# A change to a kernel

A Trainium2 kernel in raw Bass. Each change is traced through the code before it is run; then its result is given, and at the end why.

## The inputs

From the reference program:

~~~python
kernel_name = 'mk_prb_d2_jaxref_r8_bd7df1'
~~~

The reference program's inputs, by name, type and shape:

~~~text
L0_attn_x: float32 [8, 256, 128]
L0_attn_Wq: float32 [128, 128]
L0_attn_bq: float32 [128]
L0_attn_Wk: float32 [128, 128]
L0_attn_bk: float32 [128]
L0_attn_Wv: float32 [128, 128]
L0_attn_bv: float32 [128]
L0_attn_Wo: float32 [128, 128]
L0_attn_bo: float32 [128]
L0_ffn_Wr: float32 [128, 8]
L0_ffn_W1: float32 [8, 128, 512]
L0_ffn_b1: float32 [8, 512]
L0_ffn_W2: float32 [8, 512, 128]
L0_ffn_b2: float32 [8, 128]
L1_attn_Wq: float32 [128, 128]
L1_attn_bq: float32 [128]
L1_attn_Wk: float32 [128, 32]
L1_attn_bk: float32 [32]
L1_attn_Wv: float32 [128, 32]
L1_attn_bv: float32 [32]
L1_attn_Wo: float32 [128, 128]
L1_attn_bo: float32 [128]
L1_ffn_ln_scale: float32 [128]
L1_ffn_ln_bias: float32 [128]
L1_ffn_router_w: float32 [8, 128]
L1_ffn_router_b: float32 [8]
L1_ffn_up_w: float32 [8, 512, 128]
L1_ffn_up_b: float32 [8, 512]
L1_ffn_down_w: float32 [8, 128, 512]
L1_ffn_down_b: float32 [8, 128]
~~~

## The kernel

This version passes the check below. Parts that the changes do not touch are left out, as marked.

~~~python
from contextlib import ExitStack
import numpy as np
import concourse.bass as bass
from concourse import mybir
F32 = mybir.dt.float32
F32R = mybir.dt.float32r
BF16 = mybir.dt.bfloat16
U32 = mybir.dt.uint32
ALU = mybir.AluOpType
ACT = mybir.ActivationFunctionType
AX = mybir.AxisListType
P = 128
NB, T, C = 8, 256, 128
NT = NB * T // P
TPB = T // P
NH, HD = 16, 8
NKV = 4
E0, H0 = 8, 512
CAP = int(T / E0 * 1.25)
# ... lines 20 to 22 left out
HC = H0 // P
EPS = 1e-5
I32 = mybir.dt.int32
NTILE = (NT * P * 2 - E1) // P + E1
NROW = NTILE * P
GRP = 4
NGRP = (NTILE + GRP - 1) // GRP
SCALE = float(HD) ** -0.5
# ... lines 31 to 36 stand in the diff
CO_ID, CO_MASK, CO_TRI, CO_ONE = 0, P, 2 * P, 3 * P
CO_C, CO_S = 4 * P, 4 * P + T
CO_I8 = 4 * P + 2 * T
CO_IN = CO_I8 + E0
CO_SEL = CO_IN + CAP
CO_THR = CO_SEL + 4
CO_PRE = CO_THR + NT
CO_J = CO_PRE + E1 * E1
# ... lines 45 to 54 left out
def constants(w):
# ... lines 56 to 61 left out
    inv = (np.float32(1.0) / np.float32(10000.0) ** (np.arange(0, HD, 2, dtype=np.float32) / np.float32(HD))).astype(np.float32)
    ang = (np.arange(T, dtype=np.float32)[None, :] * inv[:, None]).astype(np.float32)
    cos, sin = np.cos(ang).astype(np.float32), np.sin(ang).astype(np.float32)
    for row in range(P):
        i = row % HD
        a, b = (cos, sin) if i < HD // 2 else (sin, cos)
        t[row, CO_C:CO_C + T] = a[i % (HD // 2)]
        t[row, CO_S:CO_S + T] = b[i % (HD // 2)]
# ... lines 70 to 79 left out
    for a in range(2):
        t[:, CO_BQ + 2 + a] = halves(w["L1_attn_bq"], a)
        t[0:NKV * HD, CO_BQ + 4 + a] = halves(w["L1_attn_bk"], a)
# ... lines 83 to 91 left out
def halves(x, a):
    x = x.reshape(x.shape[:-1] + (-1, 1, HD // 2, 2))[..., a]
# ... lines 94 to 109 left out
def attention_plan():
    plan = []
    for t in range(2 * NB + 3):
        a, b, c, d = (divmod(x, NB) if 0 <= x < 2 * NB else None for x in (t, t - 1, t - 2, t - 3))
        g, e = (x if 0 <= x < NB else None for x in (t - 3, t - 4))
        def add(kind, batch, *rest):
            if batch is not None:
                plan.append((kind, *batch, *rest))
# ... lines 118 to 123 left out
        for u in range(12):
# ... lines 125 to 143 left out
            if t in (1, 2) and u % 3 == 2:
                ffn0("dsm", 4 * (t - 1) + u // 3)
                ffn0("dse", 4 * (t - 1) + u // 3)
            if t in (10, 11) and u % 3 == 0:
                plan.append(("ew", 4 * (t - 10) + u // 3))
            if u == 0:
                add("pv", d, 3)
            if u == 1:
# ... lines 152 to 158 stand in the diff
                add("vev", a)
                add("otr", d)
                add("norm", d)
                if t == 0:
                    plan += [("lg",), ("route",)]
            if t == NB + 4 and u in (0, 1):
                plan.append(("r1" + "cd"[u],))
            if t == NB + 4 and u == 3:
# ... lines 167 to 173 left out
            at = 12 * (t - NB - 4) + u
            if 5 <= at < 47 and (at - 5) % 4 < 3:
                plan.append(("scat", 3 * ((at - 5) // 4) + (at - 5) % 4))
            if at in YC_AT:
                plan.append(("yc", YC_AT.index(at)))
# ... lines 179 to 182 left out
            if u == 5:
                add("ott", d)
# ... lines 185 to 191 left out
            if u == 8:
                add("res", d)
                add("pv", c, 0)
                ffn0("gt", g, 0)
                ffn0("gte", g, 0)
            if u == 9:
                add("pv", c, 1)
                layer1("px", e)
# ... lines 200 to 206 stand in the diff
        if t == FFN_AFTER:
            plan.append(("ffn",))
        if t == MOE_AFTER:
            plan.append(("moe",))
    return plan
def nat_unit(v):
    return (0, range(2 * v, 2 * v + 2)) if v < 2 else (1, range(v - 2, v - 1))
UP_BANKS, TURN_BANKS, DOWN_BANKS = ("N0", "N1", "S0"), ("M0", "S1"), ("P0", "M1")
FFN_BANKS = "N0 N1 S0 S1 M0 M1".split()
MOE_BANKS = UP_BANKS + TURN_BANKS + DOWN_BANKS
def bank_uses(item):
    kind = item[0]
    if kind == "xt":
        return [("N0 N1 S0 S1".split()[item[1] % 4], item)]
    if kind == "lg":
        return [("P0", item)]
    if kind == "cum":
        return [("P1", item)]
    if kind == "rcon":
        return [("M0", item)]
    if kind == "nat":
        return [(f"N{item[3] % 2}", item)]
# ... lines 229 to 237 stand in the diff
        return [("P1", item)]
    if kind == "qk":
        return [("M1", item)] if item[1] == 0 else [("M1", item), ("M0", item)]
    if kind == "val":
        return [("M0", item)]
    if kind == "mxt":
        return [("M1", item)]
    if kind == "dsm":
        return [("M0", item)]
    if kind == "gt":
        return [("M1" if item[3] == 0 else "M0", item)]
    if kind in ("py", "po", "px", "pl"):
        return [(f"M{item[2] % 2}", item)]
    if kind == "rank":
        return [("M0", item)]
# ... lines 253 to 257 left out
INPUTS = [
# ... lines 259 to 265 left out
def build(nc, w, table, wp_d, moe_d, b2_d, out):
    ctx = ExitStack()
    with ctx:
        def sb(name, shape, dt=F32):
            return ctx.enter_context(nc.sbuf_tensor(name, shape, dt))
# ... lines 271 to 278 left out
        K = sb("consts", [P, NCONST])
        ident, ones = K[:, CO_ID:CO_ID + P], K[:, CO_ONE:CO_ONE + P]
# ... lines 281 to 306 left out
        mhalf = sb("mhalf", [P, NT])
        stats2, mv2 = sb("stats2", [P, NT, 6]), sb("mv2", [P, NT, 2])
        rstd2 = sb("rstd2", [P, NT])
        XQ = sb("XQ", [P, 4, T], F32R)
        ROT = [sb(f"ROT{i}", [P, 4, T]) for i in range(2)]
        with ExitStack() as under:
            STK = [under.enter_context(nc.sbuf_tensor(f"STK{i}", [P, KS + 16, T], F32R)) for i in range(NSTK)]
        EW = sb("EW", [P, NSTK * (KS + 16), T])
# ... lines 315 to 323 stand in the diff
        top = sb("top", [P, NT, 8])
        tix = sb("tix", [P, NT, 8], U32)
        tif = sb("tif", [P, NT, 2])
        oh = sb("oh", [P, NT, 2, E0])
        sel = sb("sel", [P, NT, E0])
        selb = sb("selb", [P, NT + 1, E0], BF16)
        slot = sb("slot", [P, NT, 2], U32)
        home = sb("home", [1, NTILE], I32)
# ... lines 332 to 337 left out
        def late(at, n):
            return LATE[:, at:at + n]
# ... lines 340 to 343 left out
        DM = late(6656, TPB * NSLOT).rearrange("p (q e n) -> p q e n", q=TPB, e=E0)
        GM = late(7296, TPB * NSLOT).rearrange("p (q e n) -> p q e n", q=TPB, e=E0)
# ... lines 346 to 359 left out
        names = "N0 N1 S0 S1 P0 P1 M0 M1".split()
        bank = {n: ctx.enter_context(nc.psum_tensor(f"ps_{n}", [P, 512], F32)) for n in names}
        scr = [[dram(f"scr{L}_{b}", (2, P, 3, T)) for b in range(NB)] for L in range(2)]
        xs, yt = dram("xs", (NROW, C + 1)), dram("yt", (1 + 2 * NT * P + NROW, C))
        scm = [[[dram(f"scm{L}_{b}_{h}", (NH // 2, 2, T)) for h in range(2)] for b in range(NB)] for L in range(2)]
        full = {n: sem(f"full_{n}") for n in names}
        x0_in, x_in, k_in, w_in, wo_in, f_in = (sem(n) for n in ("x0_in", "x_in", "k_in", "w_in", "wo_in", "f_in"))
        const_ok, id_in, mv0_ok, rstd0_ok = sem("const_ok"), sem("id_in"), sem("mv0_ok"), sem("rstd0_ok")
        va_ok, zero_ok, ones_ok = sem("va_ok"), sem("zero_ok"), sem("ones_ok")
# ... lines 369 to 382 left out
        exp_ok, mask_ok, pv_ok = sem("exp_ok"), sem("mask_ok"), sem("pv_ok")
        ocp_ok, on_ok, ont_ok = sem("ocp_ok"), sem("on_ok"), sem("ont_ok")
# ... lines 385 to 405 left out
        def seq(L, b):
            return L * NB + b
        def released(use):
            kind = use[0]
            if kind == "xt":
                return xt0_ok, use[1] + 1
# ... lines 412 to 414 left out
                return y_ok, E0 + 2
            if kind == "rank":
                return cum_ok, 1
            if kind in ("lg", "cum", "rcon"):
                return {"lg": (lg_ok, 1), "cum": (key_ok, 1), "rcon": (rc_ok, 1)}[kind]
            L, b, n = use[1], use[2], seq(use[1], use[2])
            if kind == "nat":
                return nm_ok, 12 * n + use[3] + 1
# ... lines 423 to 431 stand in the diff
                return mlo_ok, 2 * n + use[3] + 1
            if kind == "gt":
                return gt_ok, 2 * b + use[3] + 1
            if kind in ("py", "po", "px", "pl"):
                return {"py": ys_ok, "po": x2_ok, "px": xt_ok, "pl": lg1_ok}[kind], b + 1
            return {"ott": (ont_ok, n + 1), "proj": (x1_ok, n + 1), "val": (val_ok, n + 1), "dsm": (xd_ok, b + 1)}[kind]
        def back(L, b, k):
            n = seq(L, b) - k
            return n // NB, n % NB
        before, filled, last_use, count = {}, {}, {}, dict.fromkeys(names, 0)
        def lay(plan):
            for item in plan:
                for n, use in bank_uses(item):
                    if (n, use) in filled:
                        continue
                    before[n, use] = last_use.get(n)
                    last_use[n] = use
# ... lines 449 to 455 stand in the diff
        lay(prologue + plan)
        def await_free(eng, n, use):
            if before[n, use] is not None:
                eng.wait_ge(*released(before[n, use]))
        def await_full(eng, n, use):
            eng.wait_ge(*filled[n, use])
        x_d = w["L0_attn_x"].rearrange("b (q p) c -> p (b q) c", p=P)
        out_d = out.rearrange("b (q p) c -> p (b q) c", p=P)
        def row(name):
            return w[name].rearrange("(a c) -> a c", a=1)
        def down_rows(name, n):
            return row(name).broadcast_to((P, n))
        block = ctx.enter_context(nc.Block())
        @block.sync
        def _(sp):
# ... lines 471 to 473 left out
            def stack(L, b):
                n, s = seq(L, b), seq(L, b) % NSTK
                rows = P if L == 0 else NKV * HD
                xq = XQ[:].bitcast(F32)
                sp.wait_ge(qlo_ok, n + 1)
                sp.dma_start(scr[L][b][0][:, 0:2, :], xq[:, 0:1, :].broadcast_to((P, 2, T))).then_inc(scr_w, 16)
# ... lines 480 to 483 left out
                if n >= NSTK:
                    await_full(sp, "S1", ("st", *back(L, b, NSTK), 3, 2))
# ... lines 486 to 489 left out
                for r in range(4):
                    rows = slice(24 * r, 24 * r + 24)
                    sp.dma_start(stk[rows, 0:KS, :], scr[L][b][0].rearrange("(r c d) s t -> r (d s) c t", r=4, d=HD)[r])\
                      .then_inc(stk_in[s], 16)
                    if L == 0:
                        sp.dma_start(stk[rows, KS:, :].rearrange("x (c r) t -> x r c t", r=4)[:, r],
                                     scr[L][b][1].rearrange("(r c d) s t -> r (d s) c t", r=4, d=HD)[r])\
                          .then_inc(stk_in[s], 16)
                    else:
                        sp.dma_start(stk[rows, KS + r, :], scr[L][b][1][0:NKV * HD].rearrange("(r d) s t -> r (d s) t", d=HD)[r])\
                          .then_inc(stk_in[s], 16)
            def mrow(L, b, h):
                n = 2 * seq(L, b) + h
                sp.wait_ge(mlo_ok, n + 1)
                sp.dma_start(scm[L][b][h], MS[h][:].bitcast(F32)).then_inc(scm_w[h], 16)
                sp.wait_ge(scm_w[h], 16 * (seq(L, b) + 1))
                for p in range(2):
                    r = 2 * h + p
                    sp.dma_start(STK[seq(L, b) % NSTK][QK_ROWS + 2 * r:QK_ROWS + 2 * r + 2, 0:KS, :].bitcast(F32),
                                 scm[L][b][h].rearrange("(p c) s t -> p s c t", p=2)[p])\
                      .then_inc(m_in[seq(L, b) % NSTK][h], 16)
# ... lines 511 to 549 left out
            at, to = plan.index(("ffn",)), plan.index(("moe",))
            attention(plan[first:at])
            ffn()
            sp.wait_ge(va_ok, NV)
            sp.dma_start(xs.rearrange("(j p) c -> p j c", p=P), zero[:, None, :].broadcast_to((P, NTILE, C + 1))).then_inc(xs_zero, 16)
            attention(plan[at:to])
# ... lines 556 to 563 left out
        def _(pool):
# ... lines 565 to 567 left out
            def rsqrt(tiles, done):
                pool.tensor_scalar(vpe[:, tiles], mv[:, tiles, 1], EPS, 1.0, ALU.add, ALU.mult).then_inc(pstep, 1)
# ... lines 570 to 582 left out
            pool.tensor_tensor(X[:], X[:], bob[0][:, None, :].broadcast_to((P, NT, C)), ALU.add).then_inc(xbo_ok, 1)
            pool.dma_start(B2[:].rearrange("p a c -> p (a c)"), b2_d.broadcast_to((P, NSTK * (KS + 16) * (C // 4)))).then_inc(f_in, 16)
            pool.dma_start(WP[1][:], wp_d[1]).then_inc(f_in, 16)
            pool.dma_start(bvb[1][:, 0:NKV * HD], down_rows("L1_attn_bv", NKV * HD)).then_inc(f_in, 16)
# ... lines 587 to 597 left out
            def gated(b):
                if b > 0:
                    await_full(pool, "M0", ("gt", 0, b - 1, 1))
                pool.wait_ge(dm_ok, NB + b + 1)
                pool.wait_ge(gate_ok, 1)
                pool.tensor_tensor(GM[:], DM[:], gate[:, 2 * b:2 * b + 2, :, None].broadcast_to((P, TPB, E0, CAP)),
                                   ALU.mult).then_inc(gm_ok, 1)
            def norm_a(b):
                s = slice(2 * b, 2 * b + 2)
                pool.wait_ge(mvb_ok, b + 1)
                pool.tensor_scalar(vpe[:, s], mv[:, s, 1], EPS, 1.0, ALU.add, ALU.mult).then_inc(vpea_ok, 1)
                pool.wait_ge(vpea_ok, b + 1)
                pool.tensor_tensor(rstd[:, s], vpe[:, s], mhalf[:, s], ALU.pow).then_inc(rstdb_ok, 1)
            def bias_out(b):
# ... lines 612 to 614 left out
                pool.tensor_tensor(X[:, s, :], X[:, s, :], bob[1][:, None, :].broadcast_to((P, TPB, C)), ALU.add)\
                    .then_inc(ybo_ok, 1)
            def norm_b(b):
                s = slice(2 * b, 2 * b + 2)
                pool.wait_ge(mvc_ok, b + 1)
                pool.tensor_scalar(vpe[:, s], mv2[:, s, 1], EPS, 1.0, ALU.add, ALU.mult).then_inc(vpeb_ok, 1)
                pool.wait_ge(vpeb_ok, b + 1)
                pool.tensor_tensor(rstd2[:, s], vpe[:, s], mhalf[:, s], ALU.pow).then_inc(rstdc_ok, 1)
            def rotate(b):
                n, i = b, b % 2
                pool.wait_ge(rot_ok, n + 1)
                for j, rows in ((0, P), (2, NKV * HD)):
# ... lines 627 to 629 left out
            def scatter(m):
# ... lines 631 to 636 left out
                if m == NT:
                    pool.wait_ge(scat_w, 16 * NT)
                    pool.tensor_scalar(XI[:, :, C], K[:, CO_TOK:CO_TOK + NT], 1.0, 1.0, ALU.add, ALU.mult).then_inc(tok_ok, 1)
# ... lines 640 to 666 left out
        def _(act):
# ... lines 668 to 671 left out
            def ones_rows(i):
                act.activation(STK[i][QK_ROWS:ST_ROWS, KS:, :].rearrange("x (c r) t -> x c r t", r=4),
                               K[QK_ROWS:ST_ROWS, None, CO_SEL:CO_SEL + 4, None].broadcast_to((ST_ROWS - QK_ROWS, 4, 4, T)), ACT.Copy)\
                    .then_inc(ones_ok, 1)
            def copy_xt0(i):
                n = f"{'NNSS'[i]}{i % 2}"
                await_full(act, n, ("xt", i))
                act.activation(XT[:, 512 * i:512 * (i + 1)], bank[n][:], ACT.Copy).then_inc(xt0_ok, 1)
# ... lines 680 to 687 left out
            def high(L, b):
                n, i = seq(L, b), b % 2
                if n >= 1:
                    act.wait_ge(scr_w, 64 * n)
                if L == 0:
                    await_full(act, "M1", ("qk", L, b))
                    act.activation(XQ[:, 0, :], bank["M1"][:, 0:T], ACT.Identity, bias=bcol[:, 0:1])
                    act.activation(XQ[:, 2, :], bank["M1"][:, T:2 * T], ACT.Identity, bias=bcol[:, 1:2])\
                        .then_inc(qhi_ok, 1)
                else:
                    act.wait_ge(rsub_ok, b + 1)
                    act.activation(XQ[:, 0, :], ROT[i][:, 0, :], ACT.Copy)
                    act.activation(XQ[0:32, 2, :], ROT[i][0:32, 2, :], ACT.Copy).then_inc(qhi_ok, 1)
            def exps(L, b, g, r):
                n, u = 4 * seq(L, b) + g, 3 * g + r
                s = f"S{u % 2}"
                if r == 0 and n >= 4:
                    act.wait_ge(pv_ok, n - 3)
                await_full(act, s, ("st", L, b, g, r))
                act.activation(PT[:, g, r, :], bank[s][:], ACT.Exp, scale=SCALE).then_inc(exp_ok, 1)
            def max_high(L, b, h):
                n = 2 * seq(L, b) + h
                if n >= 2:
# ... lines 711 to 723 stand in the diff
                if n >= 1:
                    await_full(act, "P1", ("proj", *back(L, b, 1)))
                act.activation(ONT[:], bank["P0"][:, 0:T], ACT.Copy).then_inc(ont_ok, 1)
            def copy_xd(b):
                await_full(act, "M0", ("dsm", 0, b))
                act.activation(xd[:, b, :, :].rearrange("c e n -> c (e n)"), bank["M0"][:, 0:NSLOT], ACT.Copy)\
                    .then_inc(xd_ok, 1)
            def copy_gt(b, k):
                if k == 0:
                    await_full(act, "M1", ("gt", 0, b, 0))
                    if b >= 2:
                        await_full(act, f"M{b % 2}", ("po", 1, b - 2))
                    n = GCH[0][1] * CAP
                    act.activation(GT[b % 2][0:n, 0:2, :], bank["M1"][0:n, :].rearrange("n (k q) -> n k q", k=2), ACT.Copy)\
                        .then_inc(gt_ok, 1)
                else:
                    await_full(act, "M0", ("gt", 0, b, 1))
                    n = GCH[2][1] * CAP
                    act.activation(GT[b % 2][0:n, 2, :], bank["M0"][0:n, 0:T], ACT.Copy)\
                        .then_inc(gt_ok, 1)
            def copy_ys(b):
                await_full(act, f"M{b % 2}", ("py", 1, b))
                if b >= 1:
                    await_full(act, f"M{(b - 1) % 2}", ("po", 1, b - 1))
                for j, (_, ne) in ((0, GCH[0]), (2, GCH[2])):
                    n, k = ne * CAP, 2 if j == 0 else 1
                    last = act.activation(ys[0:n, j:j + k, :],
                                          bank[f"M{b % 2}"][0:n, P * j:P * (j + k)].rearrange("n (k c) -> n k c", k=k), ACT.Copy)
                last.then_inc(ys_ok, 1)
            def copy_xt(b):
                await_full(act, f"M{b % 2}", ("px", 1, b))
                act.activation(XT[:, T * b:T * (b + 1)], bank[f"M{b % 2}"][:, 0:T], ACT.Copy).then_inc(xt_ok, 1)
            def ffn():
                with act.Fori(0, E0 - 1, 2) as e0:
                    for i in range(2):
                        act.activation(ucol[i][:], b1T[:, bass.ds((e0 + i) * HC, HC)], ACT.Copy).then_inc(ucol_ok, 1)
# ... lines 760 to 765 left out
            def expert_weights(e):
                at = expert_home(e)
                act.dma_start(EW[:, at:at + 4, :].rearrange("p a t -> p (a t)"), moe_d[e]).then_inc(ew_in, 16)
            def moe():
                act.activation(early[:], K[:, 0:1], ACT.Gelu)
                for j in range(NTILE):
# ... lines 772 to 775 left out
                    for m in range(HC):
                        act.activation(E_H[j % 2][:, P * m:P * (m + 1)], bank[UP_BANKS[j % 3]][:, P * m:P * (m + 1)],
# ... lines 778 to 780 left out
            def attention(plan):
                for item in plan:
# ... lines 783 to 796 left out
                    if k == "ocp":
                        copy_o(*item[1:])
# ... lines 799 to 820 left out
        def _(dve):
            chain = [0]
            def link(ins):
                chain[0] += 1
                ins.then_inc(dstep, 1)
                dve.wait_ge(dstep, chain[0])
            for i in range(NV):
                last = dve.memset(VA[i][:], 0.0)
            link(last)
# ... lines 830 to 836 stand in the diff
                link(last)
                for i in tiles:
                    last = dve.bn_aggr(mv[:, i, :], stats[:, i, :])
                last.then_inc(done, 1)
            def standardise(tiles):
                for i in tiles:
                    dve.tensor_scalar(XN[:, i, :], X[:, i, :], mv[:, i, 0:1], rstd[:, i:i + 1], ALU.subtract, ALU.mult)\
                        .then_inc(xn_ok, 1)
            def first_norm():
# ... lines 846 to 856 left out
                for dst, at in ((identb, CO_ID), (maskb, CO_MASK), (trib, CO_TRI), (oneb, CO_ONE)):
                    last = dve.tensor_copy(dst[:], K[:, at:at + P])
# ... lines 859 to 862 left out
            def top2():
                link(dve.tensor_copy(tif[:], tix[:, :, 0:2]))
                for k in range(2):
                    last = dve.tensor_tensor(oh[:, :, k, :], K[:, None, CO_I8:CO_I8 + E0].broadcast_to((P, NT, E0)),
                                             tif[:, :, k:k + 1].broadcast_to((P, NT, E0)), ALU.is_equal)
                link(last)
            def route():
                await_full(dve, "P0", ("lg",))
                dve.tensor_copy(lg[:].rearrange("p a e -> p (a e)"), bank["P0"][:, 0:NT * E0]).then_inc(lg_ok, 1)
# ... lines 872 to 874 left out
                link(last)
                for i in range(NT):
                    last = dve.max_index(tix[:, i, :], top[:, i, :], lg[:, i, :])
                link(last)
                top2()
                link(dve.tensor_tensor(sel[:], oh[:, :, 0, :], oh[:, :, 1, :], ALU.add))
                dve.tensor_copy(selb[:, 0:NT, :], sel[:]).then_inc(sel_ok, 1)
                dve.tensor_tensor(dlt[:], lg[:], top[:, :, 0:1].broadcast_to((P, NT, E0)), ALU.subtract)\
                    .then_inc(exin_ok, 1)
                dve.wait_ge(ex_ok, 1)
                link(dve.tensor_reduce(zs[:], ex[:], AX.X, ALU.add))
                link(dve.reciprocal(rz[:], zs[:]))
                dve.tensor_tensor(gate[:], ex[:], rz[:, :, None].broadcast_to((P, NT, E0)), ALU.mult).then_inc(gate_ok, 1)
            def keys():
                await_full(dve, "P1", ("cum",))
                dve.scalar_tensor_tensor(out=key[:].rearrange("p a e -> p (a e)"), in0=bank["P1"][:, 0:NT * E0],
                                         scalar=1.0, in1=sel[:].rearrange("p a e -> p (a e)"),
                                         op0=ALU.add, op1=ALU.mult).then_inc(key_ok, 1)
                dve.wait_ge(key_ok, 1)
            def row_max(L, b, u):
                n = seq(L, b)
                if u == 0 and n >= 2:
                    await_full(dve, "M1", ("mxt", *back(L, b, 2), 1))
# ... lines 898 to 900 left out
                await_full(dve, s, ("nat", L, b, u))
# ... lines 902 to 904 left out
            def low(L, b):
                n, i = seq(L, b), b % 2
                dve.wait_ge(qhi_ok, n + 1)
                if L == 0:
                    for j in range(2):
                        last = dve.scalar_tensor_tensor(out=XQ[:, 2 * j + 1, :], in0=bank["M1"][:, j * T:(j + 1) * T],
# ... lines 911 to 913 left out
                else:
                    for j, rows in ((0, P), (2, NKV * HD)):
# ... lines 916 to 918 left out
            def rotary(b):
# ... lines 920 to 923 left out
                for j, (n, rows, col) in enumerate((("M1", P, 2), ("M0", NKV * HD, 4))):
                    await_full(dve, n, ("qk", 1, b))
                    for a, tab in ((0, cosr), (1, sinr)):
                        last = dve.scalar_tensor_tensor(out=ROT[i][0:rows, 2 * j + a, :],
                                                        in0=bank[n][0:rows, a * T:(a + 1) * T],
                                                        scalar=bcol[0:rows, col + a:col + a + 1], in1=tab[0:rows, :],
                                                        op0=ALU.add, op1=ALU.mult)
                last.then_inc(rot_ok, 1)
            def values(L, b):
                n = seq(L, b)
                nk = NH if L == 0 else NKV
                await_full(dve, "M0", ("val", L, b))
                if n == 0:
                    dve.wait_ge(va_ok, NV)
# ... lines 938 to 944 stand in the diff
            def max_low(L, b, h):
                n = 2 * seq(L, b) + h
                dve.wait_ge(mhi_ok, n + 1)
                dve.tensor_tensor(MS[h][:, 1, :], bank["M1"][0:NH // 2, 0:T], MS[h][:, 0, :].bitcast(F32), ALU.subtract)\
# ... lines 949 to 962 stand in the diff
                if L == 0:
                    dve.wait_ge(xbo_ok, 1)
                else:
                    dve.wait_ge(ybo_ok, b + 1)
                    yc = sum(1 for x in plan[:plan.index(("res", 1, b))] if x[0] == "yc")
                    if yc > 0:
                        dve.wait_ge(yc_ok, yc)
                dve.tensor_tensor(X[:, 2 * b:2 * b + 2, :], bank["P1"][:, 0:T].rearrange("q (t c) -> q t c", t=2),
                                  X[:, 2 * b:2 * b + 2, :], ALU.add).then_inc(x1_ok, 1)
            def dispatch(b, again):
                if not again and b > 0:
                    await_full(dve, "M0", ("dsm", 0, b - 1))
# ... lines 975 to 978 left out
                for q in range(TPB):
                    last = dve.tensor_tensor(DM[:, q, :, :], K[:, None, CO_IN:CO_IN + CAP].broadcast_to((P, E0, CAP)),
                                             key[:, 2 * b + q, :, None].broadcast_to((P, E0, CAP)), ALU.is_equal)
                last.then_inc(dm_ok, 1)
            def router_constants():
                dve.wait_ge(f_in, 16 * 5)
                dve.tensor_scalar(rwS[:], rw, lns, None, ALU.mult).then_inc(rcin_ok, 1)
                dve.tensor_scalar(rwB[:], rw, lnb, None, ALU.mult).then_inc(rcin_ok, 1)
                await_full(dve, "M0", ("rcon",))
                dve.tensor_copy(rc[:, 0, :], bank["M0"][:, 0:E1])
                dve.tensor_tensor(rc[:, 1, :], bank["M0"][:, E1:2 * E1], rbb[:], ALU.add).then_inc(rc_ok, 1)
            def combine(b):
                s = slice(2 * b, 2 * b + 2)
                await_full(dve, f"M{b % 2}", ("po", 1, b))
# ... lines 993 to 999 left out
                link(last)
# ... lines 1001 to 1003 left out
            def normalise_x(b):
                dve.wait_ge(mvb_ok, b + 1)
                dve.wait_ge(rstdb_ok, b + 1)
                for i in (2 * b, 2 * b + 1):
                    dve.tensor_scalar(XN[:, i, :], X[:, i, :], mv[:, i, 0:1], rstd[:, i:i + 1], ALU.subtract, ALU.mult)\
# ... lines 1009 to 1012 left out
                link(last)
# ... lines 1014 to 1016 left out
            def logits(b):
                s = slice(2 * b, 2 * b + 2)
                def bc(x):
                    return x.broadcast_to((P, TPB, E1))
                await_full(dve, f"M{b % 2}", ("pl", 1, b))
# ... lines 1022 to 1024 left out
                link(dve.tensor_tensor(dlt[:, s, :], bc(mv2[:, s, 0:1]), bc(rc[:, 0:1, :]), ALU.mult))
# ... lines 1026 to 1028 left out
                link(dve.tensor_tensor(dlt[:, s, :], ex[:, s, :], bc(rstd2[:, s, None]), ALU.mult))
                link(dve.tensor_tensor(lg[:, s, :], dlt[:, s, :], bc(rc[:, 1:2, :]), ALU.add))
                for i in (2 * b, 2 * b + 1):
                    last = dve.max(top[:, i, :], lg[:, i, :])
                link(last)
                for i in (2 * b, 2 * b + 1):
                    last = dve.max_index(tix[:, i, :], top[:, i, :], lg[:, i, :])
                link(last)
            def bc(x):
                return x.broadcast_to((P, NT, E1))
            def route1c():
                top2()
                link(dve.tensor_tensor(sel[:], oh[:, :, 0, :], oh[:, :, 1, :], ALU.add))
                dve.tensor_copy(selb[:, 0:NT, :], sel[:]).then_inc(selx_ok, 1)
            def route1d():
                link(dve.tensor_tensor(tif[:], top[:, :, 0:2], top[:, :, 0:1].broadcast_to((P, NT, 2)), ALU.subtract))
                dve.sem_inc(exin_ok, 1)
            def slots():
                await_full(dve, "M0", ("rank",))
                dve.tensor_copy(cumt, bank["M0"][:, 0:(NT + 1) * E1].rearrange("p (i e) -> p i e", e=E1)).then_inc(cum_ok, 1)
                dve.wait_ge(cum_ok, 1)
                many = cmp[:, 0:NT, :].rearrange("p j e -> p (j e)").rearrange("p (e j) -> p e j", e=E1)
                link(dve.tensor_tensor(many, cumt[:, NT, :, None].broadcast_to((P, E1, NT)),
                                       K[:, None, CO_THR:CO_THR + NT].broadcast_to((P, E1, NT)), ALU.is_gt))
                link(dve.tensor_reduce(small[:, 0, :], many, AX.X, ALU.add))
                link(dve.tensor_tensor(pre, small[:, 0:1, :].broadcast_to((P, E1, E1)),
                                       K[:, CO_PRE:CO_PRE + E1 * E1].rearrange("p (a b) -> p a b", b=E1), ALU.mult))
                link(dve.tensor_reduce(small[:, 1, :], pre, AX.X, ALU.add))
                dve.tensor_tensor(small[:, 2, :], small[:, 0, :], small[:, 1, :], ALU.add)
                link(dve.scalar_tensor_tensor(out=dlt[:], in0=bc(small[:, 1:2, :]), scalar=float(P), in1=cumt[:, 0:NT, :],
                                              op0=ALU.mult, op1=ALU.add))
                for k in range(2):
                    last = dve.tensor_tensor((sel if k == 0 else ex)[:], oh[:, :, k, :], dlt[:], ALU.mult)
                link(last)
                for k in range(2):
                    last = dve.tensor_reduce(mv2[:, :, k], (sel if k == 0 else ex)[:], AX.X, ALU.add)
                link(last)
                dve.tensor_copy(slot[:], mv2[:]).then_inc(slot_ok, 1)
            def homes():
                link(dve.tensor_tensor(cmp[0:1], small[0:1, 2:3, :].broadcast_to((1, NTILE, E1)),
                                       K[0:1, CO_J:CO_J + NTILE, None].broadcast_to((1, NTILE, E1)), ALU.is_le))
                link(dve.tensor_tensor(cmp[0:1], cmp[0:1], K[0:1, None, CO_STEP:CO_STEP + E1].broadcast_to((1, NTILE, E1)),
                                       ALU.mult))
                link(dve.tensor_reduce(homef, cmp[0:1], AX.X, ALU.add))
# ... lines 1073 to 1078 left out
            def moe():
                dve.wait_ge(home_ok, 1)
                dve.wait_ge(ew_in, 16 * E1)
                def weights(j, at):
                    if j >= 2:
                        dve.wait_ge(eu_full, j - 1)
                    dve.tensor_copy(E_W1[j % 2].rearrange("p (a t) -> p a t", a=2), EW[:, bass.ds(at, 2), :]).then_inc(ew1_ok, 1)
                    if j >= 2:
                        dve.wait_ge(eh_ok, HC * (j - 1))
                    dve.tensor_copy(ucol[j % 2][:], upb[:, bass.ds(at, HC)]).then_inc(eu_in, 1)
                    dve.wait_ge(et_full, j + 1)
                    dve.tensor_copy(E_XT[j % 2], bank[TURN_BANKS[j % 2]][:, 0:P]).then_inc(et_ok, 1)
                    if j >= 2:
                        dve.wait_ge(ey_full, j - 1)
                    dve.tensor_copy(E_W2[j % 2].rearrange("p (a t) -> p a t", a=2), EW[:, bass.ds(at + 2, 2), :]).then_inc(ew2_ok, 1)
# ... lines 1094 to 1099 left out
                def evict(j, at):
# ... lines 1101 to 1103 left out
                    dve.tensor_tensor(E_Y[j % 4].rearrange("p (a c) -> p a c", a=4),
                                      bank[DOWN_BANKS[j % 2]][:, 0:C].rearrange("p (a c) -> p a c", a=4),
                                      B2[:, bass.ds(at, 4), :], ALU.add).then_inc(ey_ok, 1)
# ... lines 1107 to 1188 left out
        def _(pe):
            mm = pe.matmul
            M0, M1 = bank["M0"], bank["M1"]
            pe.wait_ge(id_in, 16)
            def xt0(i):
                n = f"{'NNSS'[i]}{i % 2}"
                pe.wait_ge(xn_ok, 4 * (i + 1))
                for j in range(4):
                    last = pe.transpose(bank[n][:, P * j:P * (j + 1)], XN[:, 4 * i + j, :], ident)
                last.then_inc(full[n], 1)
# ... lines 1199 to 1201 left out
            def router():
                pe.wait_ge(xt0_ok, 4)
                for i in range(NT):
                    last = mm(bank["P0"][:, E0 * i:E0 * (i + 1)], XT[:, P * i:P * (i + 1)], Wr, start=True, stop=True)
                last.then_inc(full["P0"], 1)
            def cum():
                await_free(pe, "P1", ("cum",))
                pe.wait_ge(const_ok, 1)
                pe.wait_ge(sel_ok, 1)
                o = bank["P1"][:, 0:NT * E0]
                mm(o, trib[:], selb[:, 0:NT, :].rearrange("p a e -> p (a e)"), start=True, stop=False)
                mm(o.rearrange("p (b q e) -> p b q e", q=2, e=E0)[:, :, 1, :], oneb[:],
                   selb[:, 0:NT, :].rearrange("p (b q) e -> p b q e", q=2)[:, :, 0, :], start=False, stop=True)\
                    .then_inc(full["P1"], 1)
            def qk(L, b):
                x = XT[:, T * b:T * (b + 1)]
                if L == 0:
                    await_free(pe, "M1", ("qk", L, b))
                    for j in range(2):
                        last = mm(M1[:, T * j:T * (j + 1)], Wqk0[:, j, :], x, start=True, stop=True)
                    last.then_inc(full["M1"], 1)
                else:
                    await_free(pe, "M1", ("qk", L, b))
                    await_free(pe, "M0", ("qk", L, b))
                    pe.wait_ge(f_in, 16 * 5)
                    for j in range(2):
                        last = mm(M1[:, T * j:T * (j + 1)], WqAB[:, j, :], x, start=True, stop=True)
                    last.then_inc(full["M1"], 1)
                    for j in range(2):
                        last = mm(M0[0:32, T * j:T * (j + 1)], WkAB[:, j, :], x, start=True, stop=True)
                    last.then_inc(full["M0"], 1)
            def val(L, b):
                n = C if L == 0 else NKV * HD
                await_free(pe, "M0", ("val", L, b))
                for q in range(TPB):
                    last = mm(M0[:, n * q:n * (q + 1)], XT[:, T * b + P * q:T * b + P * (q + 1)], Wv[L],
                              start=True, stop=True)
                last.then_inc(full["M0"], 1)
            def keep_clock(s):
                mm(s[:], identb[:], maskb[:, None, :].broadcast_to((P, 4, P)), start=True, stop=True,
                   skip_group_check=True)
            def k_slots(L, c, r, n):
                at = KS + (4 * c if L == 0 else 0) + r
                return slice(at, at + n)
            def nat(L, b, u):
# ... lines 1247 to 1250 left out
                await_free(pe, f"N{u % 2}", ("nat", L, b, u))
                if u == 0:
                    pe.wait_ge(stk_in[seq(L, b) % NSTK], stack_in_count(L, b))
# ... lines 1254 to 1256 left out
                mm(diag, identb[:], maskb[:, None, :].broadcast_to((P, many, P)), start=True, stop=False,
                   skip_group_check=True)
                stk = STK[seq(L, b) % NSTK]
                for i, c in enumerate(slots):
                    last = mm(s[:, 2 * w_ * i:2 * w_ * (i + 1)], stk[0:QK_ROWS, c, P * qt:P * (qt + 1)],
                              stk[0:QK_ROWS, k_slots(L, c, 2 * h, 2), 0:w_], start=False, stop=True, skip_group_check=True)
                last.then_inc(full[f"N{u % 2}"], 1)
            def stack_in_count(L, b):
                return 128 * (seq(L, b) // NSTK + 1)
            def m_in_count(L, b):
                return 32 * (seq(L, b) // NSTK + 1)
            def st(L, b, g, r):
                u = 3 * g + r
                s = bank[f"S{u % 2}"]
                await_free(pe, f"S{u % 2}", ("st", L, b, g, r))
                if r == 0 and g % 2 == 0:
                    pe.wait_ge(m_in[seq(L, b) % NSTK][g // 2], m_in_count(L, b))
                slots = range(2 * r, 2 * r + 2) if r < 2 else range(KS)
                n = 512 // len(slots)
                stk = STK[seq(L, b) % NSTK]
                kt = 0 if r < 2 else 1
                rows = slice(0, QK_ROWS + 4 * (g // 2 + 1))
                m = 1 if L == 0 else len(slots)
                masked = seq(L, b) >= PE_MASK
                if masked:
                    mm(s[:].rearrange("k (h q) -> k h q", h=len(slots))[:, :, 0:P], maskb[:],
                       identb[:, None, :].broadcast_to((P, len(slots), P)), start=True, stop=False, skip_group_check=True)
                for i, c in list(enumerate(slots))[::m]:
                    last = mm(s[:, n * i:n * (i + m)], stk[rows, k_slots(L, c, g, 1), P * kt:P * (kt + 1)],
                              stk[rows, c:c + m, T - n:T], start=not masked, stop=True, skip_group_check=masked)
# ... lines 1287 to 1308 stand in the diff
                await_free(pe, "M1", ("mxt", L, b, h))
                pe.wait_ge(nm_ok, 12 * n + 6 * (h + 1))
                for q in range(TPB):
# ... lines 1312 to 1329 stand in the diff
            def proj(L, b):
                n = seq(L, b)
                await_free(pe, "P1", ("proj", L, b))
                pe.wait_ge(ont_ok, n + 1)
                for q in range(TPB):
                    last = mm(bank["P1"][:, P * q:P * (q + 1)], ONT[:, P * q:P * (q + 1)], Wo[L], start=True, stop=True)
                last.then_inc(full["P1"], 1)
            def dsm(b):
                await_free(pe, "M0", ("dsm", 0, b))
# ... lines 1339 to 1341 left out
                for q in range(TPB):
                    last = mm(M0[:, 0:NSLOT], XN[:, 2 * b + q, :], DM[:, q, :, :].rearrange("p e n -> p (e n)"),
                              start=(q == 0), stop=(q == 1))
                last.then_inc(full["M0"], 1)
            def gt(b, k):
                bk = "M1" if k == 0 else "M0"
                await_free(pe, bk, ("gt", 0, b, k))
                pe.wait_ge(gm_ok, b + 1)
                for j, (e, ne) in enumerate(GCH[:2] if k == 0 else GCH[2:]):
                    at, n = e * CAP, ne * CAP
                    for q in range(TPB):
                        last = pe.transpose(bank[bk][0:n, T * j + P * q:T * j + P * (q + 1)],
                                            GM[:, q, :, :].rearrange("p e n -> p (e n)")[:, at:at + n], ident)
                last.then_inc(full[bk], 1)
            def rcon():
                await_free(pe, "M0", ("rcon",))
                pe.wait_ge(rcin_ok, 2)
                mm(M0[:, 0:E1], ones, rwS[:], start=True, stop=True)
                mm(M0[:, E1:2 * E1], ones, rwB[:], start=True, stop=True).then_inc(full["M0"], 1)
            def slots_out(b):
                m = f"M{b % 2}"
                await_free(pe, m, ("py", 1, b))
                for j, (e, ne) in enumerate(GCH):
                    last = pe.transpose(bank[m][0:ne * CAP, P * j:P * (j + 1)], xd[:, b, e:e + ne, :].rearrange("c e n -> c (e n)"),
                                        ident)
                last.then_inc(full[m], 1)
            def combine(b):
                m = f"M{b % 2}"
                await_free(pe, m, ("po", 1, b))
                pe.wait_ge(ys_ok, b + 1)
                for q in range(TPB):
                    for j, n in enumerate(ne * CAP for _, ne in GCH):
                        last = mm(bank[m][:, P * q:P * (q + 1)], GT[b % 2][0:n, j, P * q:P * (q + 1)], ys[0:n, j, :],
                                  start=(j == 0), stop=(j == 2))
                last.then_inc(full[m], 1)
            def xt(b):
                m = f"M{b % 2}"
                await_free(pe, m, ("px", 1, b))
                pe.wait_ge(xnb_ok, 2 * b + 2)
                for q in range(TPB):
                    last = pe.transpose(bank[m][:, P * q:P * (q + 1)], XN[:, 2 * b + q, :], ident)
                last.then_inc(full[m], 1)
            def logits(b):
                m = f"M{b % 2}"
                await_free(pe, m, ("pl", 1, b))
                pe.wait_ge(xt_ok, b + 1)
                for q in range(TPB):
                    last = mm(bank[m][:, E1 * q:E1 * (q + 1)], XT[:, T * b + P * q:T * b + P * (q + 1)], rwS[:],
                              start=True, stop=True)
                last.then_inc(full[m], 1)
            def rank():
                await_free(pe, "M0", ("rank",))
                pe.wait_ge(selx_ok, 1)
                o = M0[:, 0:(NT + 1) * E1].rearrange("p (i e) -> p i e", e=E1)
                mm(o[:, 0:1, :], trib[:], selb[:, 0:1, :], start=True, stop=True)
                for i in range(NT):
                    mm(o[:, i + 1:, :], oneb[:], selb[:, i:i + 1, :].broadcast_to((P, NT - i, E1)), start=(i == 0), stop=False,
                       skip_group_check=True)
                mm(o[:, 1:, :], trib[:], selb[:, 1:, :], start=False, stop=True, skip_group_check=True).then_inc(full["M0"], 1)
            def moe():
                for n in MOE_BANKS:
                    await_free(pe, n, ("moe",))
                def turn(j):
# ... lines 1405 to 1408 left out
                    pe.transpose(bank[TURN_BANKS[j % 2]][:, 0:P], E_X[j // GRP % 2][:, j % GRP, 0:C], ident).then_inc(et_full, 1)
                def up(j):
                    o = bank[UP_BANKS[j % 3]]
# ... lines 1412 to 1415 left out
                    for m in range(HC):
                        last = mm(o[:, P * m:P * (m + 1)], E_W1[j % 2][:, P * m:P * (m + 1)], E_XT[j % 2], start=True, stop=True)
                    last.then_inc(eu_full, 1)
                def down(j):
# ... lines 1420 to 1422 left out
                    for m in range(HC):
                        pe.wait_ge(eh_ok, HC * j + m + 1)
                        last = mm(bank[DOWN_BANKS[j % 2]][:, 0:C], E_H[j % 2][:, P * m:P * (m + 1)],
# ... lines 1426 to 1436 left out
            def ffn():
                for n in FFN_BANKS:
                    await_free(pe, n, ("ffn",))
# ... lines 1440 to 1483 left out
def kernel(**inputs):
# ... lines 1485 to 1488 left out
    full = {name: np.asarray(inputs[name]) for name in INPUTS}
# ... lines 1490 to 1505 left out
~~~

## The check

Each version is built for the chip and then run in the instruction-level simulator with its race detector on. The run must end, and the outputs must be finite and agree with the reference within bounds. A version can fail by a data race, a semaphore race, a deadlock, NaN or inf, wrong values, a read of memory that it has not written, or a refusal by the build. The simulator fills memory that was never written with NaN and refuses most reads of bytes that still belong to an earlier tile.

## Change 1, to the kernel above

~~~diff
--- before.py
+++ after.py
@@ -31,6 +31,7 @@
 NEG = -1e30
 NSTK = 3
 NV = 3
+VO = 18
 WARM = [(), ()]
 QK_ROWS, ST_ROWS = 96, 104
 KS = 4
@@ -152,7 +153,7 @@
                 add("mxt", c, 1)
                 add("mrow", c, 1)
                 add("stack", a)
-                add("ocp", d, 1)
+                add("ocp", d)
             if u == 2:
                 add("val", a)
             if u == 3:
@@ -200,7 +201,6 @@
                 ffn0("gt", g, 1)
                 ffn0("gte", g, 1)
             if u == 10:
-                add("ocp", c, 0)
                 layer1("pl", e)
             if u == 11:
                 add("pv", c, 2)
@@ -229,9 +229,9 @@
     if kind == "st":
         return [(f"S{(3 * item[3] + item[4]) % 2}", item)]
     if kind == "pv":
-        return [(f"P{item[3] // 2}", ("o", item[1], item[2], item[3] // 2))]
+        return [("P0", ("o", item[1], item[2]))]
     if kind == "otr":
-        return [("P0", item + (0,)), ("P1", item + (1,))]
+        return [("P1", item)]
     if kind == "ott":
         return [("P0", item)]
     if kind == "proj":
@@ -315,9 +315,9 @@
         NM = [sb(f"NM{i}", [P, 2, TPB, NH // 2]) for i in range(2)]
         MS = [sb(f"MS{i}", [NH // 2, 2, T], F32R) for i in range(2)]
         PT = sb("PT", [P, 4, 3, 512])
-        VA = [sb(f"VA{i}", [P, TPB, NH, 32]) for i in range(NV)]
-        OT = sb("OT", [P, 4 * T])
-        rcp = sb("rcp", [P, TPB, NH])
+        VA = [sb(f"VA{i}", [P, TPB, NH * 32 + 32]) for i in range(NV)]
+        OT = sb("OT", [P, 2 * T])
+        rcp = sb("rcp", [P, TPB, 4, 4])
         ON = sb("ON", [P, TPB, C])
         ONT = sb("ONT", [P, T])
         lg = sb("lg", [P, NT, E0])
@@ -423,9 +423,9 @@
             if kind == "st":
                 return exp_ok, 12 * n + 3 * use[3] + use[4] + 1
             if kind == "o":
-                return ocp_ok, 2 * n + use[3] + 1
+                return ocp_ok, n + 1
             if kind == "otr":
-                return on_ok, 2 * n + use[3] + 1
+                return on_ok, n + 1
             if kind == "qk":
                 return (qlo_ok, n + 1) if L == 0 else (rot_ok, b + 1)
             if kind == "mxt":
@@ -449,7 +449,7 @@
                     if use[0] in ("moe", "ffn"):
                         continue
                     if use[0] == "o":
-                        filled[n, use] = pv_ok, 4 * seq(use[1], use[2]) + 2 * use[3] + 2
+                        filled[n, use] = pv_ok, 4 * seq(use[1], use[2]) + 4
                     else:
                         count[n] += 1
                         filled[n, use] = full[n], count[n]
@@ -711,13 +711,11 @@
                     act.wait_ge(scm_w[h], 16 * seq(L, b))
                 await_full(act, "M1", ("mxt", L, b, h))
                 act.activation(MS[h][:, 0, :], bank["M1"][0:NH // 2, 0:T], ACT.Copy).then_inc(mhi_ok, 1)
-            def copy_o(L, b, h):
-                n = seq(L, b)
-                if n >= 1 and h == 0:
-                    await_full(act, "P1", ("otr", *back(L, b, 1), 1))
-                p = f"P{h}"
-                await_full(act, p, ("o", L, b, h))
-                act.activation(OT[:, 512 * h:512 * (h + 1)], bank[p][:], ACT.Copy).then_inc(ocp_ok, 1)
+            def copy_o(L, b):
+                if seq(L, b) >= 1:
+                    await_full(act, "P1", ("otr", *back(L, b, 1)))
+                await_full(act, "P0", ("o", L, b))
+                act.activation(OT[:], bank["P0"][:], ACT.Copy).then_inc(ocp_ok, 1)
             def copy_ont(L, b):
                 n = seq(L, b)
                 await_full(act, "P0", ("ott", L, b))
@@ -830,7 +828,8 @@
             dve.memset(zero[:], 0.0)
             dve.memset(selb[:, NT, :], 0.0)
             for i in range(NV):
-                dve.memset(VA[i][:, :, :, HD:HD + 1], 1.0).then_inc(va_ok, 1)
+                dve.memset(VA[i][:, :, VO + HD:VO + HD + 32 * NH].rearrange("k t (h w) -> k t h w", w=32)[:, :, :, 0:1], 1.0)\
+                    .then_inc(va_ok, 1)
             def moments(tiles, done):
                 for i in tiles:
                     last = dve.bn_stats(stats[:, i, :], X[:, i, :])
@@ -938,7 +937,7 @@
                     dve.wait_ge(wo_in, 16 * 2)
                 if n >= NV:
                     dve.wait_ge(pv_ok, 4 * (n - NV + 1))
-                dve.tensor_tensor(VA[n % NV][:, :, 0:nk, 0:HD],
+                dve.tensor_tensor(VA[n % NV][:, :, VO:VO + 32 * nk].rearrange("k t (h w) -> k t h w", w=32)[:, :, :, 0:HD],
                                   bank["M0"][:, 0:TPB * nk * HD].rearrange("k (t h d) -> k t h d", t=TPB, h=nk),
                                   bvb[L][:, 0:nk * HD].rearrange("k (h d) -> k h d", h=nk)[:, None, :, :]
                                   .broadcast_to((P, TPB, nk, HD)), ALU.add).then_inc(val_ok, 1)
@@ -949,14 +948,20 @@
                     .then_inc(mlo_ok, 1)
             def normalise(L, b):
                 n = seq(L, b)
+                await_full(dve, "P1", ("otr", L, b))
+                o = bank["P1"][:].rearrange("p (q e c w) -> p q e c w", q=TPB, e=2, c=4)
+                three = o[:, :, 0, :, 0:27].rearrange("p q c (g d) -> p q c g d", d=HD + 1)
                 for q in range(TPB):
-                    await_full(dve, f"P{q}", ("otr", L, b, q))
-                    o = bank[f"P{q}"][:].rearrange("q (h w) -> q h w", w=32)
-                    link(dve.reciprocal(rcp[:, q, :, None], o[:, :, HD:HD + 1]))
-                    if n >= 1 and q == 0:
-                        await_full(dve, "P0", ("ott", *back(L, b, 1)))
-                    dve.tensor_tensor(ON[:, q, :].rearrange("q (h d) -> q h d", h=NH), o[:, :, 0:HD],
-                                      rcp[:, q, :, None].broadcast_to((P, NH, HD)), ALU.mult).then_inc(on_ok, 1)
+                    dve.reciprocal(rcp[:, q, :, 0:3, None], three[:, q, :, :, HD:HD + 1])
+                link(dve.reciprocal(rcp[:, :, :, 3:4], o[:, :, 1, :, HD:HD + 1]))
+                if n >= 1:
+                    await_full(dve, "P0", ("ott", *back(L, b, 1)))
+                on = ON[:].rearrange("p q (g c d) -> p q c g d", g=4, c=4)
+                for q in range(TPB):
+                    dve.tensor_tensor(on[:, q, :, 0:3, :], three[:, q, :, :, 0:HD],
+                                      rcp[:, q, :, 0:3, None].broadcast_to((P, 4, 3, HD)), ALU.mult)
+                dve.tensor_tensor(on[:, :, :, 3, :], o[:, :, 1, :, 0:HD], rcp[:, :, :, 3:4].broadcast_to((P, TPB, 4, HD)),
+                                  ALU.mult).then_inc(on_ok, 1)
             def residual(L, b):
                 n = seq(L, b)
                 await_full(dve, "P1", ("proj", L, b))
@@ -1287,22 +1292,23 @@
                 last.then_inc(full[f"S{u % 2}"], 1)
             def pv(L, b, g):
                 n = seq(L, b)
-                bk = f"P{g // 2}"
-                if g % 2 == 0:
-                    await_free(pe, bk, ("o", L, b, g // 2))
                 if g == 0:
+                    await_free(pe, "P0", ("o", L, b))
                     pe.wait_ge(val_ok, n + 1)
                 if n < PE_MASK:
                     pe.wait_ge(mask_ok, 4 * n + g + 1)
                 else:
                     pe.wait_ge(exp_ok, 12 * n + 3 * (g + 1))
                 va = VA[n % NV]
+                at = 0 if g < 3 else T
                 for kt in range(2):
                     for c in range(4):
                         head = 4 * g + c if L == 0 else g
-                        o = bank[bk][32 * c:32 * c + 32, T * (g % 2) + P * kt:T * (g % 2 + 1)]
+                        w = 32 * head + VO - (9 * g if g < 3 else 0)
+                        o = bank["P0"][32 * c:32 * c + 32, at + P * kt:at + T]
                         pr = PT[:, g, c // 2, T * (c % 2):T * (c % 2 + 1)] if kt == 0 else PT[:, g, 2, P * c:P * (c + 1)]
-                        last = mm(o, va[:, kt, head, :], pr, start=(kt == 0), stop=(kt == 1))
+                        last = mm(o, va[:, kt, w:w + 32], pr, start=(kt == 0 and g in (0, 3)), stop=(kt == 1 and g >= 2),
+                                  skip_group_check=True)
                 last.then_inc(pv_ok, 1)
             def mxt(L, b, h):
                 n = seq(L, b)
@@ -1312,18 +1318,17 @@
                     last = pe.transpose(M1[0:8, P * q:P * (q + 1)], NM[b % 2][:, h, q, :], ident)
                 last.then_inc(full["M1"], 1)
             def otr(L, b):
-                n = seq(L, b)
-                pe.wait_ge(ocp_ok, 2 * n + 2)
+                pe.wait_ge(ocp_ok, seq(L, b) + 1)
+                await_free(pe, "P1", ("otr", L, b))
                 for q in range(TPB):
-                    await_free(pe, f"P{q}", ("otr", L, b, q))
-                    for g in range(4):
-                        last = pe.transpose(bank[f"P{q}"][:, P * g:P * (g + 1)],
-                                            OT[:, T * g + P * q:T * g + P * (q + 1)], ident)
-                    last.then_inc(full[f"P{q}"], 1)
+                    for j in range(2):
+                        last = pe.transpose(bank["P1"][:, P * (2 * q + j):P * (2 * q + j + 1)],
+                                            OT[:, T * j + P * q:T * j + P * (q + 1)], ident)
+                last.then_inc(full["P1"], 1)
             def ott(L, b):
                 n = seq(L, b)
                 await_free(pe, "P0", ("ott", L, b))
-                pe.wait_ge(on_ok, 2 * n + 2)
+                pe.wait_ge(on_ok, n + 1)
                 for q in range(TPB):
                     last = pe.transpose(bank["P0"][:, P * q:P * (q + 1)], ON[:, q, :], ident)
                 last.then_inc(full["P0"], 1)
~~~

### Trace

1. Hunks in order.
 - New constant `VO = 18`.
 - The plan has one `ocp` item per sequence, at u=1 for `d`; the u=10 item for `c` goes.
 - `bank_uses`: all four `pv` items share P0 under `("o", L, b)`, and `otr` uses P1 alone.
 - `VA` becomes [P, 2, 544], `OT` [P, 512], `rcp` [P, 2, 4, 4].
 - `released` and `filled`: `ocp_ok` n+1, `on_ok` n+1, `pv_ok` 4n+4.
 - `copy_o` copies P0 whole.
 - The ones memset and `values` use shifted columns.
 - `normalise` reads P1 with a new layout.
 - `pv` packs g=0,1,2 into P0 columns 0:256 and puts g=3 in 256:512. `otr` makes four transposes into P1; `ott` waits `on_ok` n+1.

2. VA layout. Values of head h go to 18+32h .. 18+32h+7. The slice `VO:VO+32*nk` is 18:530 for nk=16 and 18:146 for nk=4. The ones slice is 26:538, 512 wide, and its first column of each 32 is 26+32h. Head 15 has values at 498..505 and its one at 506. Everything is inside 544. The preceding `dve.memset(VA[i][:], 0.0)` fills all 544 columns, and `link(last)` orders it before the ones.

3. Do the weight windows catch a neighbour head? The start is w = 32·head+18−9g for g<3.
 - g=0, head 0: 18..49; the next head starts at 50.
 - g=1, head 4: 137..168; own block 146..154 at offset 9, the previous block ends at 122, the next starts at 178.
 - g=2, head 8: 256..287; own block 274..282 at offset 18, the previous block ends at 250.
 - g=3, head 15: 498..529, offset 0, the last column 529 < 544.
 - Layer 1, head = g: g=2 gives 64..95, own block 82..90; g=3 gives 114..145, and stale layer-0 head 4 starts at 146.
 Each window holds one nine-column block and zeros. The suspicion closes.

4. PSUM bits, one quadrant c. With g=0, kt=0, `start` is true: bits are cleared over the 2 KiB bank in that quadrant, and columns 0:256 are overwritten and set. kt=1 adds on 128:256. g=1 and g=2 have start False and add over 0:256 (kt=0) and 128:256 (kt=1), where bits are set. Their rows outside the own nine receive zero times finite exps. g=3, kt=0 starts: the bits are cleared again, 256:512 is overwritten, and kt=1 adds on 384:512. Does this second clear destroy g=0..2? The Trainium skill's PSUM page states that `first_mm` clears bits and not data, and nothing adds to 0:256 afterwards. The four c values use different quadrants, so no clear crosses between them. All 128 partitions by 512 columns are written before the copy. A PE use of P0 between the groups would break the sum, so the schedule needs checking.

5. P0 in plan order. `pv c,0` comes at u=8, `pv c,1` at u=9, `pv c,2` at u=11, and `pv d,3` at u=0 of the next t. `ocp d` follows at u=1, `ott d` at u=5, then `pv` of the next sequence at u=8. `otr` no longer touches P0, and `lg` runs at t=0, before any `pv` (c exists from t=2). No printed use falls inside an open group.

6. P0 waits. Only g=0 does `await_free`; its predecessor is `ott` of the previous sequence (`ont_ok`, n) or `lg` (`lg_ok`, 1). `ott` has predecessor `("o", L, b)`, released at `ocp_ok` n+1. For n=0: `pv_ok` reaches 4, `copy_o` waits 4·0+4, `ocp_ok` becomes 1, and both `otr` and `ott` wait 1. For n=7: 32, then 8. For n=15: 64, then 16. In `lay`, the repeated key on the second to fourth `pv` hits `continue`, so `before` is computed once. `full["P0"]` is counted for `lg` and `ott` only, and is incremented there only.

7. P1. Uses run `cum`, then `otr`, `proj`, `otr`, `proj`. `otr` increments `full["P1"]` once, as `lay` counts it once. It waits for `x1_ok` of the previous `proj`; `res` on the vector queue sits at u=8 of the preceding t, before this `norm`. `proj` waits `on_ok` n+1, incremented by the last multiply that reads P1. Could earlier multiplies still read P1 then? The skill's PSUM page calls the vector queue strict FIFO, and the DRAIN section of its VectorE page says the next op starts only once the pipe empties; a multiply issued earlier ends its reads before the later one ends. The vector readers are therefore covered.

8. OT reuse: `copy_o` for n>=1 waits for P1 `otr` of n−1, whose four transposes are the last readers of OT. Tensor-engine matmuls complete in program order, so the increment on the last covers all. OT has 512 columns; `T*j + P*q` peaks at 384, ending at 512.

9. Layout in `normalise`. Transpose block 2q+j holds q tokens of half j; column 32c+w within it is OT partition 32c+w. The rearrangement (q e c w) = 2·2·4·32 = 512 matches with e=j. `three` is [P,2,4,3,9]: g at 9g, the denominator at 8. Reciprocal shapes: [P,4,3,1] on both sides, twice, and [P,2,4,1] on both sides. Multiplies: out `on[:, q, :, 0:3, :]` is [P,4,3,8], in [P,4,3,8]; the last is [P,2,4,8] on both. `on` maps (g c d) to column 8(4g+c)+d, which is head 4g+c, as `pv` defines for layer 0; in layer 1, query head 4g+c uses key head g. Each operand has three free dims, as the existing `values` instruction has. One PSUM input per instruction is used and the writes go to SBUF.

10. rcp hazards. Is the reciprocal-to-multiply dependence covered? The first two reciprocals carry no link, and the third does; its wait is met after the third completes, behind the first two in the queue. Rewriting rcp for n+1 follows `await_full` on `otr` n+1, which the tensor engine issues after `x1_ok` n, itself after `on_ok` n. ON is rewritten after `ott` n−1 has filled P0. Both close.

11. Deadlock. `copy_o` d at u=1 needs `pv d,3` at u=0, which needs exps or masks issued earlier; `pv c,0` at u=8 needs the ACT copy after `ott` at u=5. `pv c,2` used to wait on P1 and now waits on no bank. Removing the u=10 copy removes no increment anyone still waits for at the old count: the printed consumers all moved from 2n+… to n+1. `moe` takes P0 after the last `ott`. The exact plan line of the ACT copy after `ott` is left out; the former `pv c,0` had that same predecessor, so this edge is not altered.

12. Remaining: `VA` reuse waits `pv_ok` 4·(n−NV+1), all groups of the sequence NV back, still right. SBUF per partition: VA grows 768 bytes, OT shrinks 2048. Whether left-out lines view `OT` or wait on `ocp_ok` or `on_ok` cannot be told.

13. Weighing. No fault follows from the printed lines. The riskiest new access is the unstarted accumulation of g=1 and g=2 into P0 columns 0:256, closed by `start=(kt == 0 and g in (0, 3))` together with the zero columns of VA and the single `("o", L, b)` use. The forecast is a pass, with doubt left only for unprinted consumers.

Verdict before the run: it passes the check (chance of passing: 90 in 100).

### Result

The version deadlocked.

~~~text
DeadlockException: Deadlock detected!
simulate(): machine quiescent with 10 timeline(s) still parked — deadlock:
  Core 0: PE waits for ACT, ACT waits for PE.
  The program has branches, so an instruction said to be still to come may never run.
  Core 0: PE is stuck at I-8163 (EventSemaphore, just before kernel.py:1414): ocp_ok (Sem160) is 13 and must be >= 14. ACT I-2235 (Activation, kernel.py:718) would add 1, but comes 202 instructions after I-1954, where ACT is stuck; 2 more instructions would add to it.
  Core 0: ACT is stuck at I-1954 (Activation, kernel.py:775): eu_full (Sem209) is 0 and must be >= 1. PE I-8171 (Matmult, kernel.py:1422) would add 1, but comes 7 instructions after I-8163, where PE is stuck; 38 more instructions would add to it.
  Core 0: SP is stuck at I-478 (DMACopy, kernel.py:530): et_full (Sem205) is 0 and must be >= 4. PE I-8164 (Matmult, kernel.py:1414) would add 1, but comes 1 instruction after I-8163, where PE is stuck; 38 more instructions would add to it.
  Core 0: DVE is stuck at I-3656 (TensorCopy, kernel.py:1095): et_full (Sem205) is 0 and must be >= 1. PE I-8164 (Matmult, kernel.py:1414) would add 1, but comes 1 instruction after I-8163, whe
~~~

## Trying a fix

PE is stuck on `ocp_ok` 13 >= 14 just before line 1414, the transpose in `turn`, so inside `moe()`. By `released`, 14 is n+1 for `("o", 1, 5)`, n=13. `MOE_BANKS` includes P0, and `moe` is laid after a whole t: `pv c` 0 to 2 of n=13 are in P0, while `pv d,3` and `ocp d` follow at the next t. ACT is already in its own `moe`, waiting for `eu_full`, 202 instructions before that copy. Formerly `ocp c,0` at u=10 emptied P0 and the half-open group was in P1, which `moe` avoids. The single `("o", L, b)` use on P0 reversed this; step 11 assumed `ott` came last. `moe` must use the bank now closed, P1. `FFN_BANKS` holds neither bank. The message is cut in its DVE line.

~~~diff
--- before.py
+++ after.py
@@ -212,5 +212,5 @@
 def nat_unit(v):
     return (0, range(2 * v, 2 * v + 2)) if v < 2 else (1, range(v - 2, v - 1))
-UP_BANKS, TURN_BANKS, DOWN_BANKS = ("N0", "N1", "S0"), ("M0", "S1"), ("P0", "M1")
+UP_BANKS, TURN_BANKS, DOWN_BANKS = ("N0", "N1", "S0"), ("M0", "S1"), ("P1", "M1")
 FFN_BANKS = "N0 N1 S0 S1 M0 M1".split()
 MOE_BANKS = UP_BANKS + TURN_BANKS + DOWN_BANKS
~~~

At that boundary P1 was last used by `proj` of n=12, released by `x1_ok` 13 from `res` at u=8, ahead of `moe` in the vector queue. P0 keeps its open sum untouched until `pv d,3`. The next `otr` should wait for the release of `moe` on P1 through `lay`. The printed `evict` and `down` index `DOWN_BANKS`. The remaining risk is a left-out line naming P0 or P1 directly, or wrong values that the deadlock hid; a pass is likely. Chance of passing: 90 in 100.

The patched version passed the check.

The run shows that taking `moe` off P0 removes the deadlock and that the values which it hid agree with the reference within the bounds; the patched version was not run on a chip. The patch cures the fault: P0 keeps its open sums, and the change stays whole. It gives up nothing visible, since `otr` already had to follow `moe` when it wrote P0. The printed lines show no other place to mend. What `released` returns for `moe` stands in left-out lines, so the wait of the next `otr` on P1 rests on the run.

## Why change 1 failed

The rule comes from the code and the message: each engine's stream stops at its unmet wait, so a wait must not depend on an instruction that stands behind the waiting engine's own later work. A chip would hang too (not run). Before the change, the evacuation at u=10 of the same trip protected these lines.

The trace in hindsight. Step 11 went wrong: "`moe` takes P0 after the last `ott`". The printed `if t == MOE_AFTER:` stands inside the loop over t, and every t from 2 to 17 ends with `c` open in P0. Step 11 also dismissed the removed u=10 copy by counts alone, without its position.

Step 5 said "No printed use falls inside an open group" after checking only `ocp`, `ott`, `otr` and `lg`, though `DOWN_BANKS` named P0. Step 6 made the same omission: it gave `ott` the predecessor `("o", L, b)` for every sequence, but for n=13 `moe` stood between the two as a use of P0. In the patched version that predecessor is right.

Step 7 overstates the VectorE page: a next op that is not held starts earlier than the drained pipe. Its strict FIFO citation stands, and the passing run raised no race over these reads.

Step 13 left doubt only for unprinted consumers, though `moe` and its banks are printed. The value of `MOE_AFTER` is left out, and the message puts it at 15, where `c` is n=13.

To carry over. When a change merges accumulation groups into one bank use or moves its evacuation later, list every other claimant of that bank that the plan places before the evacuation, such as `moe` through `MOE_BANKS`, and check that neither the releasing instruction nor anything it waits for depends on work that stands behind the claimant's wait.
